# A change to a kernel

A Trainium2 kernel in raw Bass. Each change is traced through the code before it is run; then its result is given, and at the end why.

## The inputs

From the reference program:

~~~python
kernel_name = 'mk_gnn_preln_d4_gnn_r8_5c631a'
~~~

The reference program's inputs, by name, type and shape:

~~~text
x: float32 [12500, 64]
src: int32 [200000]
dst: int32 [200000]
edge_attr_64: float32 [200000, 64]
edge_weight: float32 [200000]
edge_weight_n2: float32 [200000]
L0_gnn_msg_W1: float32 [192, 64]
L0_gnn_msg_b1: float32 [64]
L0_gnn_msg_W2: float32 [64, 64]
L0_gnn_msg_b2: float32 [64]
L0_gnn_upd_W1: float32 [128, 64]
L0_gnn_upd_b1: float32 [64]
L0_gnn_upd_W2: float32 [64, 64]
L0_gnn_upd_b2: float32 [64]
L1_gnn_W: float32 [64, 64]
L1_gnn_b: float32 [64]
L1_gnn_deg_coeff: float32 [2]
L1_gnn_coeff_param: float32 [3]
L1_gnn_scale_param: float32 [1]
L2_gnn_W1_l: float32 [64, 64]
L2_gnn_b1_l: float32 [64]
L2_gnn_W1_r: float32 [64, 64]
L2_gnn_W2_l: float32 [64, 64]
L2_gnn_b2_l: float32 [64]
L2_gnn_W2_r: float32 [64, 64]
L3_gnn_attn_w: float32 [128, 1]
L3_gnn_lin_w: float32 [64, 128]
L3_gnn_lin_b: float32 [64]
~~~

## The kernel

This version passes the check below. Parts that the changes do not touch are left out, as marked.

~~~python
from contextlib import ExitStack
import concourse.bass as bass
from concourse import mybir
P = 128
D = 64
TPC = 8
CE = P * TPC
U = 8
LEAD = 4
HOTS = 4
KEPT = (2, 6)
KRING = 6
EARLY = (2, 3)
GT = 10
XG = 42
NEG = -1.0e30
BIG = 1.0e30
TOP = 96
SB = 256
TG = 30
# ... lines 21 to 23 left out
JP = TG // 2
# ... lines 25 to 33 left out
        self.sem, self.before = sem, 0
    def at(self, g):
        return self.before + g + 1
def gnn_kernel(nc, a, out):
    N, E = a["x"].shape[0], a["src"].shape[0]
    def loop(eng, start, end):
        return nc.Fori(start, end, engines=bass.OrderedEngineSet([eng.engine]), hint_back_edge=True)
    C = -(-E // CE)
    NG = -(-(N + P) // (2 * P * GT)) * 2
    NT = NG * GT
    NPAD = NT * P
# ... lines 45 to 49 left out
    NGR = -(-E // GE)
    NSB = -(-N // SB)
    TWICE_G = NGR * GE - E
    assert NGR % 2 and NSB % 2 and NSB // 2 == 24 and E >= GE
    with ExitStack() as ctx:
        def sb(name, shape, dt=F32):
            return ctx.enter_context(nc.sbuf_tensor(name, shape, dt))
        def sem(name):
            return ctx.enter_context(nc.semaphore(name))
# ... lines 59 to 73 left out
        soft = dram("soft", (NPAD, D + 2))
        kept_chunks = [c for c in range(C - 1) if c % U in KEPT]
        kept_rows = dram("kept_rows", (len(kept_chunks), P, TPC * D))
        soft_dst = dram("soft_dst", (NPAD, 1))
        X = sb("X", [P, NT, D])
        acc = sb("acc", [P, NPAD])
# ... lines 80 to 82 left out
        base_i = sb("base_i", [1, C], I32)
        rounds_i = sb("rounds_i", [1, 1], I32)
        ident = sb("ident", [P, P])
# ... lines 86 to 88 left out
        small = sb("small", [P, 32])
# ... lines 90 to 94 left out
        rounds2_i = sb("rounds2_i", [1, 1], I32)
        rounds3_i = sb("rounds3_i", [1, 1], I32)
        rebuild3_i = sb("rebuild3_i", [1, 1], I32)
        rebuild_i = sb("rebuild_i", [1, 1], I32)
        upper = sb("upper", [P, P], BF16)
        select = sb("select", [P, 2 * TG], BF16)
        before_j = sb("before_j", [TG, TG], BF16)
        ones30 = sb("ones30", [TG, P], BF16)
# ... lines 103 to 108 stand in the diff
        w_msg2 = sb("w_msg2", [D + 1, D])
        w_msg2T = sb("w_msg2T", [D, D + 1])
        w_fold = sb("w_fold", [D + 1, D + 1])
        w_upd2 = sb("w_upd2", [D + 1, D])
        w_att = sb("w_att", [D + 1, D])
        w_r1 = sb("w_r1", [D + 1, D])
        w_l1 = sb("w_l1", [D, D])
        w_r2 = sb("w_r2", [D + 1, D])
# ... lines 117 to 122 left out
        ps = ctx.enter_context(nc.psum_tensor("ps", [P, 8, 512], F32))
# ... lines 124 to 127 left out
        def hold(eng):
            eng.sem_inc(s_held, 1)
        def bc(v, shape):
            return v.broadcast_to(shape)
# ... lines 132 to 138 left out
        def by_edge(v, lo, n):
            return v[lo:lo + n * CE].rearrange("(c p j) -> p c j", p=P, j=TPC)
        s_z = sem("zeroed")
        with nc.Block() as block:
            W1, U1 = a["L0_gnn_msg_W1"], a["L0_gnn_upd_W1"]
            loads += [
                (X[:, 0:FULL, :], a["x"][0:FULL * P].rearrange("(t p) d -> p t d", p=P)),
                (X[0:TAIL, FULL, :], a["x"][FULL * P:N]),
# ... lines 147 to 168 left out
            def _(sp):
                sp.wait_ge(s_z, 4)
# ... lines 171 to 174 left out
            def _(act):
                act.wait_ge(s_z, 4)
                with nc.allow_non_contiguous_dma("columns of small weights"):
# ... lines 178 to 182 left out
            def _(pool):
                pool.memset(ident[:], 0.0).then_inc(s_i, 1)
                pool.memset(lower[:], 1.0).then_inc(s_i, 1)
                pool.iota(iota_f[:], [[1, P]], base=0, channel_multiplier=0, allow_small_or_imprecise_dtypes=True).then_inc(s_i, 1)
                pool.iota(trash[:], [[1, 1]], base=N, channel_multiplier=1, allow_small_or_imprecise_dtypes=True).then_inc(s_i, 1)
                pool.wait_ge(s_i, 4)
                pool.affine_select(out=ident[:], in_=ident[:], compare_op=ALU.not_equal, fill=1.0, base=0,
# ... lines 190 to 206 left out
            def _(dve):
                dve.memset(X[:, FULL:NT, :], 0.0).then_inc(s_z, 1)
                dve.memset(w_in[D:D + 1, 0:D], 0.0).then_inc(s_z, 1)
                dve.memset(w_own[D:D + 1, D:D + 2], 0.0).then_inc(s_z, 1)
                dve.memset(w_edge[:], 0.0).then_inc(s_z, 1)
                dve.memset(w_hm[:], 0.0).then_inc(s_z, 1)
                dve.memset(w_fold[:, D:D + 1], 0.0).then_inc(s_z, 1)
                dve.wait_ge(s_z, 6)
                dve.memset(w_hm[D:D + 1, D:D + 1], 1.0).then_inc(s_z, 1)
                dve.memset(w_fold[D:D + 1, D:D + 1], 1.0).then_inc(s_z, 1)
# ... lines 217 to 227 stand in the diff
        outs = [0, 0]
        keepN = keep[:].rearrange("p (t d) -> p t d", d=D)
        psT = ps[0:D, 0:3, :].rearrange("p b q -> p (b q)")
        SPAN, PB = 66, 7
        parts = [(b, PB * b, min(PB, GT - PB * b)) for b in range(-(-GT // PB))]
        FIRST, SECOND = 3, 5
        def tiles_of(b, n, lo, hi):
            return ps[:, b, 0:n * SPAN].rearrange("p (t m) -> p t m", m=SPAN)[:, :, lo:hi]
        def each(v, n=GT):
            return v.rearrange("p (t o) -> p t o", o=1).broadcast_to([P, n, D])
# ... lines 238 to 250 left out
        def phase(name, take, plan, rows, early=None, counting=None):
            with ExitStack() as scratch:
                used = []
                def pair(n, shape):
                    return [scratch.enter_context(nc.sbuf_tensor(f"{name}_{n}{k}", shape, F32)) for k in range(2)]
# ... lines 256 to 258 left out
                zN, zT, rN = (pair("zN", [P, GT, D]), pair("zT", [D + 1, GT * P]), pair("rN", [P, GT, D + 1])) if take == "msg" else (None,) * 3
                tN = pair("tN", [P, GT, D]) if take in (None, "sage1", "sage2", "soft") else None
                tS = pair("tS", [P, GT, 1])
                rest = rN if take == "msg" else xc
# ... lines 263 to 278 left out
                def store(k):
                    table, buf, cols, step, _ = rows[k]
                    def f(sp, g, s, turn):
                        after(sp, step, g)
                        hold(sp)
                        with nc.allow_non_contiguous_dma("a column of scores"):
                            sp.dma_start(node_rows(table, g), group_of(T, g)[:, :, 0:cols] if buf == "T" else src_of[buf][s][:, :, 0:cols]).then_inc(out_sem[k][s], 16)
# ... lines 286 to 530 left out
                if take in ("prop", "sage1", "sage2"):
                    @block.gpsimd
                    def _(pool):
                        for g in range(NG):
                            nodes = slice(g * (GT * P), (g + 1) * (GT * P))
                            if take != "prop":
                                after(pool, "sums", g)
                            done(pool.memset(acc[0:TOP, nodes], 0.0), "zeroed")
                            if take == "sage2":
                                done(pool.memset(acc[TOP:TOP + 1, nodes], NEG), "no_max")
            for k in range(len(rows)):
# ... lines 542 to 546 left out
        gathered = [sem(f"gathered{k}") for k in range(U)]
# ... lines 548 to 551 left out
        def zero_records():
            half = REC0 + 3300
            with nc.Block() as block:
                @block.vector
                def _(dve):
                    dve.memset(acc[:, REC0:half], 0.0).then_inc(s_acc0, 1)
                @block.gpsimd
                def _(pool):
                    pool.memset(acc[:, half:REC1], 0.0).then_inc(s_acc0, 1)
                    pool.memset(acc[:, DST0:DST1], 0.0).then_inc(s_acc0, 1)
        def move_bases(dve, to_start):
            if to_start:
                dve.tensor_copy(base_bc[:], base0[:]).then_inc(s_next, 1)
            else:
                dve.tensor_scalar(base_bc[:], base_bc[:], float(P), float(N), ALU.add, ALU.min).then_inc(s_next, 1)
            dve.drain()
# ... lines 568 to 574 stand in the diff
                kept_in = {h: scope.enter_context(nc.semaphore(f"{name}_kept{h}")) for h in kept}
                def buf(n, shape, dt=F32, k=2):
                    return [scope.enter_context(nc.sbuf_tensor(f"{name}_{n}{i}", shape, dt)) for i in range(k)]
# ... lines 578 to 584 stand in the diff
                    B[n] = buf(n, shape, dt, k)
                load_inc = 16 * ((win_table is not None) + edges)
                with nc.Block() as block:
                    @block.vector
                    def _(dve):
                        if "msg" in B:
                            for m in B["msg"]:
                                dve.memset(m[:, :, D:D + 1], 1.0).then_inc(s_const, 1)
                            n_const[0] += len(B["msg"])
                            dve.wait_ge(s_const, n_const[0])
                        move_bases(dve, True)
                rounds = nc.values_load(rounds_i[0:1, 0:1], min_val=1, max_val=NT)
                with nc.Fori(0, rounds) as r:
                    def at(c, back=0):
                        return c + (1 + U - back)
                    def chunks(eng, *stages):
                        def iteration(i, k, hi):
                            for lag, body in stages:
                                s = k - lag
                                if s < hi and not (isinstance(i, int) and i * U + s < 0):
                                    body((i * U) + s, s % U, i + (s // U + 1), isinstance(i, int) and i * U + s == C - 1)
                        for k in range(U):
                            iteration(0, k, U)
                        with loop(eng, 1, C // U) as i:
                            for k in range(U):
                                iteration(i, k, U)
                        for k in range(C % U + max(lag for lag, _ in stages)):
                            iteration(C // U, k, C % U)
                    def wait_gather(eng, h, turn):
                        if h in kept:
# ... lines 615 to 617 left out
                    def wait_loads(eng, h, turn):
                        eng.wait_ge(loaded[h % 2], turn * (U // 2 * load_inc) + (h // 2 + 1 - U // 2) * load_inc)
                    K = dict(S=S, B=B, at=at, rows_user=rows_user, oh_user=oh_user, wait_gather=wait_gather, wait_loads=wait_loads, chunks=chunks)
                    def run(eng, key):
                        chunks(eng, *[(lag, lambda c, h, turn, last, f=f: f(K, eng, c, h, turn)) for lag, f in programs[key]])
                    def gather(eng, c, h, turn):
                        if h in kept:
                            return
                        eng.wait_ge(S[rows_user], at(c, U))
                        eng.wait_ge(S["idx"], at(c))
                        hold(eng)
                        for j in range(TPC):
                            if j and j % 2 == 0:
                                user, back = paces[j // 2 - 1]
                                if not (isinstance(c, int) and at(c, back) <= 0):
                                    eng.wait_ge(S[user], at(c, back))
                                    hold(eng)
                            gather_tile(eng, h, j)
                    def gather_tile(eng, h, j):
                        eng.indirect_dma_start(B["G"][h][:, j, :], None, src_table, bass.IndirectOffsetOnAxis(
                            ap=B["idx"][h][:, j:j + 1], axis=0)).then_inc(gathered[h], 16)
                    with nc.Block() as block:
                        if load_inc:
                            @block.sync
                            def _(sp):
                                def body(c, h, turn, last):
                                    b = h % 2
                                    if win_table is not None:
                                        first = sp.value_load(base_i[0:1, bass.ds(c, 1)], min_val=0, max_val=N)
# ... lines 647 to 653 stand in the diff
                                        lo = E - CE if last else c * CE
                                        rows = a["edge_attr_64"][bass.ds(lo, CE), :].rearrange("(p j) d -> p j d", j=TPC)
                                        sp.dma_start(B["edge"][b][:], rows).then_inc(loaded[b], 16)
                                def load_kept(c, h, turn, last):
                                    if h in kept:
                                        sp.wait_ge(S[rows_user], at(c, U))
                                        hold(sp)
                                        q = (turn + -1) * len(kept) + kept.index(h)
                                        sp.dma_start(B["G"][h][:].rearrange("p j d -> p (j d)"), kept_rows[bass.ds(q, 1)].rearrange("o p n -> p (o n)")).then_inc(kept_in[h], 16)
# ... lines 663 to 667 left out
                        def _(dve):
                            for s in S.values():
                                dve.sem_inc(s, U)
                            run(dve, "dve")
                            dve.wait_ge(S[last_stage], at(C - 1))
# ... lines 673 to 679 left out
                    with nc.Block() as block:
                        @block.gpsimd
                        def _(eng):
                            landed = [(k not in kept) * (C // U + (k < C % U)) * (16 * TPC) for k in range(U)]
# ... lines 684 to 688 left out
                        def _(sp):
                            for s in [*S.values(), *loaded, *kept_in.values(), s_held]:
# ... lines 691 to 693 left out
        def wide(v, m):
            return v.rearrange("p (j o) -> p j o", o=1).broadcast_to([P, TPC, m])
        iota_all = iota_f[:].rearrange("p (o n) -> p o n", o=1).broadcast_to([P, TPC, P])
        banks = lambda b: ps[:, b:b + 2, :].rearrange("p b q -> p (b q)").rearrange("p (j n) -> p j n", n=P)
        def one_hot(K, dve, c, h, turn):
            S, B, at, b = K["S"], K["B"], K["at"], h % 2
            dve.tensor_scalar(B["drel"][b][:], cols_of(dstf, c), base_bc[:, bass.ds(c, 1)], None, ALU.subtract).then_inc(S["drel"], 1)
            dve.wait_ge(S[K["oh_user"]], at(c, HOTS))
            dve.wait_ge(S["drel"], at(c))
            dve.tensor_tensor(B["OH"][h % HOTS][:], iota_all, wide(B["drel"][b][:], P), ALU.is_equal).then_inc(S["oh"], 1)
        def copy_indices(K, act, c, h, turn):
            S, B, at = K["S"], K["B"], K["at"]
            act.wait_ge(S[K["rows_user"]], at(c, U))
            hold(act)
            act.activation(B["idx"][h][:], cols_of(srci, c), ACT.Copy).then_inc(S["idx"], 1)
        def turn_one_hot(K, pe, c, h, turn):
            S, B, at, b = K["S"], K["B"], K["at"], h % 2
            pe.wait_ge(S["oh"], at(c))
            pe.wait_ge(S["oht"], at(c, 1))
            for j in range(TPC):
                ins = pe.transpose(banks(0)[:, j, :], B["OH"][h % HOTS][:, j, :], ident[:])
            ins.then_inc(S["oh_turned"], 1)
        def take_one_hot(K, act, c, h, turn, user):
            S, B, at, b = K["S"], K["B"], K["at"], h % 2
            act.wait_ge(S["oh_turned"], at(c))
            act.wait_ge(S[user], at(c, 2))
            act.activation(B["OHT"][b][:], banks(0), ACT.Copy).then_inc(S["oht"], 1)
        def sum_by_node(K, pe, rows, m, c, h):
            S, B, at = K["S"], K["B"], K["at"]
            pe.wait_ge(S["acc"], at(c, 2))
            for j in range(TPC):
                ins = pe.matmul(ps[0:m, 6 + h % 2, 0:P], rows(j), B["OH"][h % HOTS][:, j, :], start=(j == 0), stop=(j == TPC - 1))
            ins.then_inc(S["sums"], 1)
        def add_sums(K, dve, m, c, h):
            S, at = K["S"], K["at"]
            first = dve.value_load(base_i[0:1, bass.ds(c, 1)], min_val=0, max_val=N)
            dve.wait_ge(S["sums"], at(c))
            dve.wait_ge(S["acc"], at(c, 1))
            w = acc[0:m, bass.ds(first, P)]
            dve.tensor_tensor(w, w, ps[0:m, 6 + h % 2, 0:P], ALU.add).then_inc(S["acc"], 1)
        def msg_dve_split(K, dve, c, h, turn):
# ... lines 735 to 738 left out
            dve.tensor_copy(hi, B["win"][b][:]).then_inc(S["wp_hi"], 1)
            dve.wait_ge(S["wp_hi"], at(c))
            dve.tensor_tensor(B["wrest"][b][:], B["win"][b][:], hi, ALU.subtract).then_inc(S["wp_rest"], 1)
# ... lines 742 to 744 left out
            dve.tensor_tensor(lo, B["wrest"][b][:], mid, ALU.subtract).then_inc(S["wp_lo"], 1)
        def msg_dve(K, dve, c, h, turn):
            S, B, at, b = K["S"], K["B"], K["at"], h % 2
            dve.wait_ge(S["pre"], at(c))
            dve.wait_ge(S["sums"], at(c, 2))
            K["wait_gather"](dve, h, turn)
            dve.tensor_tensor(B["msg"][b][:, :, 0:D], ps[:, 4 + b, :].rearrange("p (j d) -> p j d", d=D), B["G"][h][:], ALU.add).then_inc(S["summed"], 1)
        def msg_dve_add(K, dve, c, h, turn):
            add_sums(K, dve, D + 1, c, h)
        def msg_act_prep(K, act, c, h, turn):
# ... lines 755 to 757 left out
            act.activation(B["edgeT"][b][:], banks(2)[:, 0:TPC // 2, :], ACT.Copy).then_inc(S["edgeT"], 1)
        def msg_act(K, act, c, h, turn):
            S, B, at, b = K["S"], K["B"], K["at"], h % 2
            act.wait_ge(S["summed"], at(c))
            act.activation(B["msg"][b][:, :, 0:D], B["msg"][b][:, :, 0:D], ACT.Relu).then_inc(S["msg"], 1)
# ... lines 763 to 771 left out
        def msg_pe(K, pe, c, h, turn):
            S, B, at, b = K["S"], K["B"], K["at"], h % 2
            pe.wait_ge(S["edgeT"], at(c))
            pe.wait_ge(S["oht"], at(c))
# ... lines 776 to 784 left out
        def msg_pe_sum(K, pe, c, h, turn):
            S, B, at, b = K["S"], K["B"], K["at"], h % 2
            pe.wait_ge(S["msg"], at(c))
# ... lines 788 to 811 left out
        def group_setup():
            with ExitStack() as scope:
                def buf(n, shape, dt=F32):
                    return scope.enter_context(nc.sbuf_tensor("g_" + n, shape, dt))
                src_i, dst_i, ew, ew2, dst = g_src_i, g_dst_i, g_ew, g_ew2, g_dst
                src, blk, part, soft_p = (buf(n, [P, NGR, TG]) for n in ("src", "blk", "part", "softplus"))
# ... lines 818 to 820 left out
                with nc.Block() as block:
# ... lines 822 to 829 left out
                    def _(dve):
# ... lines 831 to 833 left out
                        dve.scalar_tensor_tensor(soft_p[:], ew2, -1.0, ew2, ALU.mult, ALU.min).then_inc(plus, 1)
# ... lines 835 to 837 left out
                        dve.tensor_scalar(part[:], src[:], 1.0 / SB, 0.5 / SB - 0.5, ALU.mult, ALU.add).then_inc(made, 1)
                        dve.wait_ge(made, 3)
                        dve.tensor_scalar(blk[:], part[:], ROUND, ROUND, ALU.add, ALU.subtract).then_inc(made, 1)
# ... lines 841 to 844 left out
                        dve.tensor_scalar(recs[:, :, 1, :], part[:], 1.0, None, ALU.add).then_inc(made, 1)
# ... lines 846 to 854 left out
                        dve.tensor_tensor(ew, ew, part[:], ALU.mult).then_inc(weighed, 1)
# ... lines 856 to 862 left out
                        dve.tensor_tensor(recs[:, :, 4, :], ew, recs[:, :, 3, :], ALU.subtract).then_inc(weighed, 1)
# ... lines 864 to 882 left out
                    def _(act):
                        act.wait_ge(plus, 1)
                        act.activation(soft_p[:], soft_p[:], ACT.Exp).then_inc(plus, 1)
                        act.wait_ge(plus, 2)
                        act.activation(soft_p[:], soft_p[:], ACT.Ln, bias=small[:, 1:2]).then_inc(plus, 1)
# ... lines 888 to 905 left out
        def clear_beside(pool):
            for lo, hi in ((0, REC0), (REC1 + TPC * D, KEPT0), (KEPT0 + 3 * TPC * D, DST0), (DST1 + 2 * TPC * D, NPAD)):
                pool.memset(acc[:, lo:hi], 0.0).then_inc(s_acc0, 1)
        def finish_kept(pool):
# ... lines 910 to 914 left out
            pool.memset(acc[:, REC1:REC1 + TPC * D], 0.0).then_inc(s_acc0, 1)
            pool.memset(acc[:, DST1:DST1 + 2 * TPC * D], 0.0).then_inc(s_acc0, 1)
            pool.memset(acc[:, KEPT0:KEPT0 + 3 * TPC * D], 0.0).then_inc(s_acc0, 1)
            pool.inc_swdge_sem(gathered[0:KRING], [n * (16 * TPC) for n in count], mode="sub")
        def build_slots(name, groups, depth, final):
            with ExitStack() as scope:
# ... lines 921 to 923 left out
                loaded = [scope.enter_context(nc.semaphore(f"{name}_loaded{k}")) for k in range(depth)]
                left = [scope.enter_context(nc.semaphore(f"{name}_left{k}")) for k in range(depth)]
                def buf(n, shape, dt=F32, k=depth):
                    return [scope.enter_context(nc.sbuf_tensor(f"{name}_{n}{i}", shape, dt)) for i in range(k)]
# ... lines 928 to 932 left out
                oh, carry, totS = buf("oh", [P, JP, NSB, 2], BF16), buf("carry", [TG, JP, NSB, 2], BF16), buf("totS", [TG, NSB, 2], BF16)
# ... lines 934 to 936 left out
                cols, ids, rows = buf("cols", [P, 2, NSB]), buf("ids", [P, 2 * NSB], BF16), buf("rows", [2 * NSB, P], BF16)
# ... lines 938 to 941 left out
                def at(g, back=0):
                    return g + (1 + depth - back)
# ... lines 944 to 961 left out
                def sp_body(sp, g, b, turn):
                    sp.wait_ge(S["fields"], at(g, depth))
                    hold(sp)
                    sp.dma_start(recb[b][:].rearrange("p k j -> p (k j)"), rec_b[bass.ds(g, 1)].rearrange("o p n -> p (o n)")).then_inc(loaded[b], 16)
                    sp.dma_start(recf[b][:], rec_f[bass.ds(g, 1)].rearrange("o p n -> p (o n)")).then_inc(loaded[b], 16)
                def sp_store(sp, g, b, turn):
                    sp.wait_ge(S["rows"], at(g))
                    sp.wait_ge(S["base"], at(g))
                    hold(sp)
                    sp.dma_start(srow[bass.ds(g, 1)].rearrange("o (s n) -> (o s) n", n=P), rows[b][0:NSB, :]).then_inc(left[b], 16)
                    sp.dma_start(pair_rows[:, 0, bass.ds(g * P, P)], rows[b][0:NSB, :]).then_inc(left[b], 16)
                    sp.dma_start(pair_rows[:, 1, bass.ds(g * P, P)], rows[b][NSB:2 * NSB, :]).then_inc(left[b], 16)
                    sp.dma_start(dcol[bass.ds(g, 1)].rearrange("o p n -> p (o n)"), cols[b][:, 0, :]).then_inc(left[b], 16)
                    sp.dma_start(bcol[:, bass.ds(g * NSB, NSB)], cols[b][:, 1, :]).then_inc(left[b], 16)
                def dve_body(dve, g, b, turn):
# ... lines 977 to 981 left out
                    else:
                        field, target = lambda k: recb[b][:, k, :], recf[b][:]
                        dve.wait_ge(loaded[b], (turn + 1) * 32)
                    dve.tensor_tensor(oh[b][:], iota_s[:], over_s(field(0), NSB), ALU.is_equal).then_inc(S["oh"], 1)
                    dve.tensor_scalar(dlo[b][:], target, gbase[:, bass.ds(g, 1)], -1.0, ALU.subtract, ALU.subtract).then_inc(S["dlo"], 1)
                    dve.tensor_scalar(t[b][:, 0, :], target, gbase[:, bass.ds(g, 1)], SB / 2 - 0.5, ALU.subtract, ALU.subtract).then_inc(S["off"], 1)
                    dve.wait_ge(S["routed"], at(g, depth))
                    dve.wait_ge(S["oh"], at(g))
# ... lines 990 to 993 left out
                    dve.tensor_tensor(carry[b][:], over_j(totS[b][:]), over_s(before_j[:], NSB), ALU.mult).then_inc(S["carry"], 1)
# ... lines 995 to 998 left out
                    dve.tensor_tensor(t[b][:, 1, :], t[b][:, 0, :], t[b][:, 0, :], ALU.mult).then_inc(S["inside"], 1)
                    dve.wait_ge(S["cnt"], at(g))
                    dve.tensor_tensor(flat(prod[b][:]).rearrange("p (k n) -> p k n", n=NB), ps[:, 1:4, 0:NB], flat(oh[b][:]).rearrange("p (k n) -> p k n", n=NB),
                                      ALU.mult).then_inc(S["prod"], 1)
# ... lines 1003 to 1006 left out
                    dve.tensor_scalar(t[b][:, 3, :], t[b][:, 2, :], gstate[:, 2:3], -1.0, ALU.subtract, ALU.subtract).then_inc(S["late"], 1)
# ... lines 1008 to 1176 left out
        STEPS, BATCH, RING = NSB // 2 + 1, 5, 5
# ... lines 1178 to 1181 left out
        def att_slots():
            with ExitStack() as scope:
# ... lines 1184 to 1194 left out
                with nc.Fori(0, rounds) as r:
                    with ExitStack() as inner:
                        def buf(n, shape, dt=F32, k=2):
                            return [inner.enter_context(nc.sbuf_tensor(f"att_{n}{i}", shape, dt)) for i in range(k)]
                        near = acc[:, 0:WIN // 2].bitcast(BF16).rearrange("p (g h k d) -> p g h k d", g=NGR, h=2, k=3)
                        left = acc[:, WIN // 2:NPAD]
                        RW = 2 * PC * P
                        rows = [left[:, k * (RW // 2):(k + 1) * (RW // 2)].bitcast(BF16).rearrange("p (f n) -> p f n", f=2) for k in range(2)]
# ... lines 1203 to 1210 left out
                        def sp_load(sp, i, s):
# ... lines 1212 to 1215 left out
                            if isinstance(i, int) and i == 0 and s < QS:
                                for g in range(q * PC, q * PC + m):
                                    first = sp.value_load(gbase_i[0:1, g:g + 1], min_val=0, max_val=N)
# ... lines 1219 to 1257 left out
                        def dve_v(dve, i, s):
# ... lines 1259 to 1262 left out
                            dve.tensor_tensor(V[s % 4][:, 0:m, :], C_[s % 4][:, 0:m, 0:D], w, ALU.mult).then_inc(S["v"], 1)
                        def dve_rest(dve, i, s):
# ... lines 1265 to 1267 left out
                            dve.tensor_tensor(v, v, Vp[s % 4][:, 0:m, 0:D], ALU.subtract).then_inc(S["rest"], 1)
                        def dve_lo(dve, i, s):
                            b, q, n, m = place(i, s)
                            dve.wait_ge(S["mid"], n + 1)
                            dve.tensor_tensor(Vp[s % 4][:, 0:m, 2 * D:3 * D], V[s % 4][:, 0:m, :], Vp[s % 4][:, 0:m, D:2 * D], ALU.subtract).then_inc(S["lo"], 1)
# ... lines 1273 to 1284 left out
                        def dve_dot(dve, i, s):
# ... lines 1286 to 1290 left out
                            dve.tensor_tensor(prod[:, 0:m, :], ps[:, s % 2, 0:m * W65].rearrange("p (c d) -> p c d", d=W65), C_[s % 4][:, 0:m, :], ALU.mult).then_inc(S["prod"], 1)
# ... lines 1292 to 1295 left out
                        def dve_weight(dve, i, s):
# ... lines 1297 to 1305 left out
                            dve.tensor_tensor(t[:, 3, 0:w], t[:, 1, 0:w], t[:, 2, 0:w], ALU.mult).then_inc(S["sim"], 1)
                            dve.wait_ge(S["sim"], p + 1)
                            dve.scalar_tensor_tensor(t[:, 4, 0:w], t[:, 3, 0:w], 0.0, mine[:, 0, :], ALU.max, ALU.mult).then_inc(S["pos"], 1)
                            dve.scalar_tensor_tensor(t[:, 5, 0:w], t[:, 3, 0:w], 0.0, mine[:, 1, :], ALU.min, ALU.mult).then_inc(S["neg"], 1)
# ... lines 1310 to 1391 left out
        def slot_sums(name):
            with ExitStack() as scope:
# ... lines 1394 to 1408 left out
                with nc.Fori(0, rounds) as r:
                    with ExitStack() as inner:
                        def buf(n, shape, dt=F32, k=2):
                            return [inner.enter_context(nc.sbuf_tensor(f"{name}_{n}{i}", shape, dt)) for i in range(k)]
                        rows, ohT = buf("rows", [P, 2 * BATCH * P], BF16, RING), buf("ohT", [P, 2, 2 * BATCH * P], BF16)
# ... lines 1414 to 1416 left out
                        G, red = buf("G", [P, 2, 3 * D], BF16, RING), buf("red", [P, 2, D])
# ... lines 1418 to 1420 left out
                        def sp_load(sp, i, s):
# ... lines 1422 to 1426 left out
                            if q % BATCH == 0:
# ... lines 1428 to 1430 left out
                                sp.dma_start(rows[ring][:, 0:w], srow[bass.ds(g, 1), 2 * q * P:2 * q * P + w].broadcast_to([P, w])).then_inc(rows_in[ring], 16)
# ... lines 1432 to 1454 left out
                        def dve_add(dve, i, s):
# ... lines 1456 to 1458 left out
                            first = dve.value_load(gbase_i[0:1, bass.ds(g, 1)], min_val=0, max_val=N)
# ... lines 1460 to 1470 left out
                        def dve_chunk(dve, i, s):
# ... lines 1472 to 1475 left out
                            dve.tensor_scalar(chunk_off[k][:], chunk_dst[:, bass.ds(n, 1), :].rearrange("p o j -> p (o j)"), base_bc[:, bass.ds(n + (C - XG), 1)], None, ALU.subtract).then_inc(S["coff"], 1)
# ... lines 1477 to 1480 left out
                        def dve_chunk_add(dve, i, s):
# ... lines 1482 to 1484 left out
                            first = dve.value_load(base_i[0:1, bass.ds(n + (C - XG), 1)], min_val=0, max_val=N)
# ... lines 1486 to 1504 left out
                        def act_take(act, i, s):
# ... lines 1506 to 1508 left out
                            act.activation(G[s % RING][:, 0:m, :], ps[:, s % RING, 0:m * 3 * D].rearrange("p (c n) -> p c n", c=m), ACT.Copy).then_inc(S["taken"], 1)
# ... lines 1510 to 1532 left out
                        def pe_turn(pe, i, s):
# ... lines 1534 to 1539 left out
                            hold(pe)
                            for half in range(2):
                                ins = pe.transpose(ps[0:D, 7, half * P:(half + 1) * P], red[s // STEPS][:, half, :], ident[:])
                            ins.then_inc(S["turned"], 1)
                        with nc.Block() as block:
                            @block.sync
                            def _(sp):
                                with nc.allow_non_contiguous_dma("rows for every partition"):
# ... lines 1548 to 1571 left out
                                for s in [*S.values(), *rows_in, *cols_in, s_held]:
                                    sp.sem_clear(s)
                    build_slots(name + "_next", rebuild, 1, False)
        def soft_act_prep(K, act, c, h, turn):
            S, B, at, b = K["S"], K["B"], K["at"], h % 2
            act.wait_ge(S["oh_turned"], at(c))
            act.wait_ge(S["top"], at(c, 2))
            act.activation(B["pen"][b][:], banks(0), ACT.Identity, bias=small[:, 8:9], scale=BIG)
            act.wait_ge(S["spread"], at(c, 2))
# ... lines 1581 to 1647 stand in the diff
            sp2 = ps[:, 4, 0:2 * TPC].rearrange("p (j k) -> p k j", k=2)
            K["wait_gather"](dve, h, turn)
            dve.wait_ge(S["spread"], at(c))
            dve.tensor_tensor(e[:, 0], G[:, :, D + 1], sp2[:, 0], ALU.add).then_inc(S["e1"], 1)
            dve.wait_ge(S["e1"], at(c))
            dve.scalar_tensor_tensor(e[:, 1], e[:, 0], 0.01, e[:, 0], ALU.mult, ALU.max).then_inc(S["e2"], 1)
            dve.wait_ge(S["e2"], at(c))
            dve.tensor_tensor(e[:, 2], e[:, 1], sp2[:, 1], ALU.subtract).then_inc(S["e3"], 1)
            dve.wait_ge(S["e3"], at(c))
            dve.tensor_scalar(e[:, 3], e[:, 2], 0.0, None, ALU.min).then_inc(S["e4"], 1)
        def soft_dve_msg(K, dve, c, h, turn):
            S, B, at, b = K["S"], K["B"], K["at"], h % 2
            dve.wait_ge(S["ex"], at(c))
            dve.wait_ge(S["sums"], at(c, 2))
            dve.tensor_tensor(B["msg"][b][:], B["G"][h][:, :, 0:D + 1], wide(B["e"][b][:, 4], D + 1), ALU.mult).then_inc(S["msg"], 1)
        def soft_dve_add(K, dve, c, h, turn):
            S, B, at, b = K["S"], K["B"], K["at"], h % 2
# ... lines 1665 to 1681 stand in the diff
                sp.dma_start(dst, src).then_inc(ld_index, 16)
        counts = ExitStack()
        count_s = counts.enter_context(nc.sbuf_tensor("count_s", [P, JP, NSB, 2], BF16))
        count_slot = counts.enter_context(nc.sbuf_tensor("count_slot", [P, JP, P, 2], BF16))
        s_counted = sem("counted")
        def count_tiles(pool):
            pool.iota(count_s[:], [[0, JP], [1, NSB], [0, 2]], base=0, channel_multiplier=0, allow_small_or_imprecise_dtypes=True).then_inc(s_counted, 1)
            pool.iota(count_slot[:], [[0, JP], [1, P], [0, 2]], base=1, channel_multiplier=0, allow_small_or_imprecise_dtypes=True).then_inc(s_counted, 1)
# ... lines 1690 to 1694 left out
        work = acc[:, 4 * C * TPC:]
# ... lines 1696 to 1700 left out
        with nc.Block() as block:
# ... lines 1702 to 1716 left out
            def _(dve):
# ... lines 1718 to 1724 left out
                dve.scalar_tensor_tensor(coef[:, 7:8], coef[:, 6:7], -1.0, coef[:, 6:7], ALU.mult, ALU.min).then_inc(c_v, 1)
                dve.tensor_reduce(coef[:, 8:9], coef[:, 2:5], AX, ALU.max).then_inc(c_v, 1)
                dve.wait_ge(c_v, 6)
                dve.tensor_scalar(coef[:, 2:5], coef[:, 2:5], coef[:, 8:9], None, ALU.subtract).then_inc(c_v, 1)
# ... lines 1729 to 1734 left out
                dve.tensor_scalar(coef[:, 10:13], coef[:, 10:13], coef[:, 9:10], coef[:, 6:7], ALU.mult, ALU.mult).then_inc(c_v, 1)
# ... lines 1736 to 1750 left out
                dve.tensor_tensor(hi_bc, hi_bc, base_bc[:], ALU.subtract).then_inc(c_v, 1)
                dve.tensor_copy(base0[:], base_bc[:])
                dve.tensor_copy(base_i[:], base_bc[0:1, :]).then_inc(c_v, 1)
                dve.wait_ge(c_v, 26)
                dve.tensor_reduce(small[:, 6:7], hi_bc, AX, ALU.max).then_inc(c_v, 1)
                dve.tensor_scalar(lim, iota_f[:, 0:NT], float(P), None, ALU.mult).then_inc(c_v, 1)
                dve.wait_ge(c_v, 28)
                dve.tensor_scalar(lim, lim, small[:, 6:7], None, ALU.is_le).then_inc(c_v, 1)
                dve.wait_ge(c_v, 29)
                dve.tensor_reduce(small[:, 7:8], lim, AX, ALU.add).then_inc(c_v, 1)
                dve.wait_ge(c_v, 30)
                dve.tensor_copy(rounds_i[:], small[0:1, 7:8]).then_inc(c_v, 1)
                dve.wait_ge(c_v, 31)
            @block.scalar
            def _(act):
                act.wait_ge(c_v, 7)
                act.activation(coef[:, 10:13], coef[:, 2:5], ACT.Exp).then_inc(c_a, 1)
                act.activation(coef[:, 7:8], coef[:, 7:8], ACT.Exp).then_inc(c_a, 1)
                act.wait_ge(c_a, 2)
                act.activation(coef[:, 7:8], coef[:, 7:8], ACT.Ln, bias=small[:, 1:2]).then_inc(c_a, 1)
            @block.tensor
            def _(pe):
# ... lines 1773 to 1777 left out
                pe.transpose(ps[0:D, 6, 0:D], w_lin[:, D:2 * D], ident[0:D, 0:D]).then_inc(c_p, 1)
# ... lines 1779 to 1787 left out
        edge_pass("msg", "drel oh idx oh_turned oht edge_turned edgeT wp_hi wp_rest wp_mid wp_lo pre summed msg sums acc", msg_src, D,
# ... lines 1789 to 1792 left out
                  rows_user="summed", win_user="wp_rest", win_table=msg_dst, wcols=D, edges=True, oht=BF16, kept=KEPT,
                  paces=(("sums", U), ("oh_turned", U - 3), ("pre", U - 2)))
# ... lines 1795 to 1797 left out
        phase("after_msg", "msg", {"v": [(4, "rest"), (2, "xc"), (1, "z"), (2, "var"), (2, "h"), (3, "wh"), (1, "x_msg"), (3, "norm2"), (4, "lo")],
                                   "a": [(2, "square"), (2, "std"), (0, "sums"), (2, "hT"), (1, "zT"), (4, "mid"), (3, "wh_square"), (3, "norm"), (3, "hi")],
# ... lines 1800 to 1806 left out
        first_edge = XG * GE - (C - XG) * CE
        whole, part = first_edge // CE, first_edge % CE // TPC
        assert XG % 2 == 0 and 0 <= first_edge and whole < XG and part % 32 == 0
        s_chunks, s_masked = sem("chunk_columns"), sem("chunks_masked")
        with nc.Block() as block:
# ... lines 1812 to 1817 left out
            def _(dve):
                dve.tensor_copy(chunk_iota[:], iota_f[:].rearrange("p (o n t) -> p o n t", o=1, t=1).broadcast_to([P, TPC // 2, P, 2])).then_inc(s_masked, 1)
# ... lines 1820 to 1822 left out
                if part:
                    dve.memset(chunk_dst[0:part, whole, :], -4.0 * P).then_inc(s_masked, 1)
# ... lines 1825 to 1829 left out
        phase("after_sage1", "sage1", {"v": [(1, "mean"), (2, "rest"), (2, "own"), (2, "lo")], "a": [(0, "sums"), (1, "hi"), (2, "mid"), (1, "hT")],
# ... lines 1831 to 1837 left out
        again = sem("edge_columns_again")
        with nc.Block() as block:
            @block.sync
            def _(sp):
                sp.dma_start(dstf[:].rearrange("p c j -> p (c j)"), dst_kept[:]).then_inc(again, 16)
                sp.dma_start(srci[:].rearrange("p c j -> p (c j)"), src_kept[:]).then_inc(again, 16)
                sp.wait_ge(again, 32)
        phase("after_sage2", "sage2", {"v": [(1, "mean"), (2, "xc"), (2, "var"), (3, "scores"), (2, "h")],
# ... lines 1846 to 1860 stand in the diff
        with nc.Block() as block:
            @block.sync
            def _(sp):
                sp.dma_start(out[0:FULL * P].rearrange("(t p) d -> p t d", p=P), X[:, 0:FULL, :]).then_inc(s_out, 16)
                sp.dma_start(out[FULL * P:N], X[0:TAIL, FULL, :]).then_inc(s_out, 16)
                sp.wait_ge(s_out, 32)
def kernel(**inputs):
    import numpy as _np
# ... lines 1869 to 1881 left out
~~~

## The check

Each version is built for the chip and then run in the instruction-level simulator with its race detector on. The run must end, and the outputs must be finite and agree with the reference within bounds. A version can fail by a data race, a semaphore race, a deadlock, NaN or inf, wrong values, a read of memory that it has not written, or a refusal by the build. The simulator fills memory that was never written with NaN and refuses most reads of bytes that still belong to an earlier tile.

## Change 1, to the kernel above

~~~diff
--- before.py
+++ after.py
@@ -103,6 +103,7 @@
         ident_b = sb("ident_b", [P, P], BF16)
         iota256 = sb("iota256", [P, SB], BF16)
         iota_p1 = sb("iota_p1", [P, 2])
+        ones65 = sb("ones65", [1, D + 1])
         w_in = sb("w_in", [D + 1, 3 * D])
         w_edge = sb("w_edge", [2 * D, 2 * D])
         w_upd1 = sb("w_upd1", [D, D])
@@ -217,11 +218,12 @@
                 dve.memset(small[:, 0:1], 1.0e-5).then_inc(s_z, 1)
                 dve.memset(small[:, 1:2], 1.0).then_inc(s_z, 1)
                 dve.memset(small[:, 8:9], -BIG).then_inc(s_z, 1)
+                dve.memset(ones65[:], 1.0).then_inc(s_z, 1)
                 dve.wait_ge(s_i, 6)
                 dve.tensor_copy(ident_b[:], ident[:]).then_inc(s_z, 1)
                 dve.memset(gstate[:], 0.0).then_inc(s_z, 1)
                 dve.memset(cmax[:], 0.0).then_inc(s_z, 1)
-                dve.wait_ge(s_z, 14)
+                dve.wait_ge(s_z, 15)
         steps = {}
         s_ones = sem("ones_row")
         out_sem = [[sem(f"rows_out{k}_{s}") for s in range(2)] for k in range(2)]
@@ -568,7 +570,7 @@
             dve.tensor_copy(base_i[:], base_bc[0:1, :]).then_inc(s_next, 1)
             dve.drain()
         def edge_pass(name, stages, src_table, cols, bufs, programs, rows_user, oh_user="sums", win_user="pre",
-                      last_stage="acc", win_table=None, wcols=0, edges=False, oht=F32, kept=(), paces=()):
+                      last_stage="acc", win_table=None, wcols=0, wroom=0, edges=False, oht=F32, kept=(), paces=()):
             with ExitStack() as scope:
                 S = {n: scope.enter_context(nc.semaphore(f"{name}_{n}")) for n in stages.split()}
                 loaded = [scope.enter_context(nc.semaphore(f"{name}_loaded{k}")) for k in range(2)]
@@ -578,7 +580,7 @@
                 B = {"G": buf("G", [P, TPC, cols], k=U), "idx": buf("idx", [P, TPC], I32, k=U),
                      "OH": buf("OH", [P, TPC, P], k=HOTS), "drel": buf("drel", [P, TPC])}
                 if win_table is not None:
-                    B["win"], B["OHT"] = buf("win", [P, wcols]), buf("OHT", [P, TPC, P], oht)
+                    B["win"], B["OHT"] = buf("win", [P, wcols + wroom]), buf("OHT", [P, TPC, P], oht)
                 if edges:
                     B["edge"] = buf("edge", [P, TPC, D])
                 for n, shape, dt, k in bufs:
@@ -647,7 +649,7 @@
                                         sp.wait_ge(S[win_user], at(c, 2))
                                         hold(sp)
                                         with nc.allow_non_contiguous_dma("a window's column"):
-                                            sp.dma_start(B["win"][b][:], win_table[bass.ds(first, P), 0:wcols]).then_inc(loaded[b], 16)
+                                            sp.dma_start(B["win"][b][:, 0:wcols], win_table[bass.ds(first, P), 0:wcols]).then_inc(loaded[b], 16)
                                     if edges:
                                         sp.wait_ge(S["edge_turned"], at(c, 2))
                                         hold(sp)
@@ -1581,67 +1583,68 @@
             act.activation(B["OHT"][b][:], banks(0), ACT.Copy).then_inc(S["oht"], 1)
         def soft_act_ratio(K, act, c, h, turn):
             S, B, at, b = K["S"], K["B"], K["at"], h % 2
-            act.wait_ge(S["em"], at(c))
-            act.activation(B["Q"][b][:, 0:TOP], B["q"][b][:, 7:8].broadcast_to([P, TOP]), ACT.Exp).then_inc(S["ratio"], 1)
+            act.wait_ge(S["less"], at(c))
+            act.activation(B["ab"][b][:], B["ab"][b][:], ACT.Exp).then_inc(S["ratio"], 1)
         def soft_act_ex(K, act, c, h, turn):
             S, B, at, b = K["S"], K["B"], K["at"], h % 2
             act.wait_ge(S["e4"], at(c))
             act.activation(B["e"][b][:, 4], B["e"][b][:, 3], ACT.Exp).then_inc(S["ex"], 1)
         def soft_pe_spread(K, pe, c, h, turn):
             S, B, at, b = K["S"], K["B"], K["at"], h % 2
-            pe.wait_ge(S["em"], at(c))
+            pe.wait_ge(S["peak"], at(c))
             pe.wait_ge(S["oht"], at(c))
             pe.wait_ge(S["e3"], at(c, 1))
             for j in range(TPC):
-                ins = pe.matmul(ps[:, 4, 2 * j:2 * j + 2], B["OHT"][b][:, j, :], B["em"][b][:], start=True, stop=True)
+                ins = pe.matmul(ps[:, 4, 2 * j:2 * j + 2], B["OHT"][b][:, j, :], B["win"][b][:], start=True, stop=True)
             ins.then_inc(S["spread"], 1)
+        def soft_pe_peaks(K, pe, c, h, turn):
+            S, B, at, b = K["S"], K["B"], K["at"], h % 2
+            pe.wait_ge(S["peak"], at(c))
+            pe.wait_ge(S["top_row"], at(c, 1))
+            pe.matmul(ps[0:TOP + 1, 5, b * P:(b + 1) * P], B["win"][b][:, 1:2].broadcast_to([P, TOP + 1]), ident[:], start=True, stop=True).then_inc(S["peaks"], 1)
         def soft_pe_scores(K, pe, c, h, turn):
             S, B, at, b = K["S"], K["B"], K["at"], h % 2
             K["wait_gather"](pe, h, turn)
             pe.wait_ge(S["top"], at(c, 1))
             for j in range(TPC):
-                pe.transpose(banks(2)[:, j, :], B["G"][h][:, j, D + 1:D + 2].broadcast_to([P, P]), ident[:])
-            pe.wait_ge(S["mrow"], at(c))
-            pe.wait_ge(S["top_row"], at(c, 1))
-            pe.matmul(ps[:, 5, 2 * P:2 * P + 1], B["mrow"][b][:], small[0:1, 1:2], start=True, stop=True).then_inc(S["old"], 1)
-        def soft_pe_rows(K, pe, c, h, turn):
+                ins = pe.transpose(banks(2)[:, j, :], B["G"][h][:, j, D + 1:D + 2].broadcast_to([P, P]), ident[:])
+            ins.then_inc(S["scores"], 1)
+        def ratios(b):
+            return ps[0:D + 1, 6 + b, P:3 * P]
+        def soft_pe_ratio(K, pe, c, h, turn):
             S, B, at, b = K["S"], K["B"], K["at"], h % 2
             pe.wait_ge(S["ratio"], at(c))
-            pe.wait_ge(S["scaled"], at(c, 2))
-            pe.matmul(ps[0:TOP + 1, 5, b * P:(b + 1) * P], B["Q"][b][:], ident[:], start=True, stop=True).then_inc(S["rows"], 1)
+            pe.wait_ge(S["acc"], at(c, 2))
+            pe.matmul(ratios(b), ones65[:], B["ab"][b][:], start=True, stop=True).then_inc(S["rows"], 1)
         def soft_pe_sum(K, pe, c, h, turn):
             pe.wait_ge(K["S"]["msg"], K["at"](c))
             sum_by_node(K, pe, lambda j: K["B"]["msg"][h % 2][:, j, :], D + 1, c, h)
-        def soft_dve_old(K, dve, c, h, turn):
-            S, B, at, b = K["S"], K["B"], K["at"], h % 2
-            first = dve.value_load(base_i[0:1, bass.ds(c, 1)], min_val=0, max_val=N)
-            dve.wait_ge(S["top_row"], at(c, 1))
-            dve.wait_ge(S["old"], at(c, 2))
-            hold(dve)
-            dve.tensor_copy(B["mrow"][b][:], acc[TOP:TOP + 1, bass.ds(first, P)]).then_inc(S["mrow"], 1)
         def soft_dve_top(K, dve, c, h, turn):
             S, B, at, b = K["S"], K["B"], K["at"], h % 2
-            q, em, t_dst = B["q"][b], B["em"][b], B["win"][b]
-            dve.wait_ge(S["old"], at(c))
+            q, win = B["q"][b], B["win"][b]
+            dve.wait_ge(S["scores"], at(c))
             dve.wait_ge(S["oht"], at(c))
             hold(dve)
             dve.tensor_tensor_reduce(B["junk"][0][:], two_banks(2), B["pen"][b].rearrange("p j n -> p (j n)"), 1.0, NEG, ALU.add, ALU.max,
-                                     q[:, 2:3]).then_inc(S["top"], 1)
-            dve.tensor_copy(q[:, 0:1], ps[:, 5, 2 * P:2 * P + 1])
+                                     q[:, 0:1]).then_inc(S["top"], 1)
+            K["wait_loads"](dve, h, turn)
             dve.wait_ge(S["top"], at(c))
-            dve.tensor_tensor(q[:, 1:2], ps[:, 5, 2 * P:2 * P + 1], q[:, 2:3], ALU.max).then_inc(S["new"], 1)
-            K["wait_loads"](dve, h, turn)
-            dve.wait_ge(S["new"], at(c))
+            dve.tensor_tensor(q[:, 1:2], q[:, 0:1], win[:, 0:1], ALU.add).then_inc(S["u"], 1)
+            dve.wait_ge(S["u"], at(c))
+            dve.scalar_tensor_tensor(win[:, 1:2], q[:, 1:2], 0.01, q[:, 1:2], ALU.mult, ALU.max).then_inc(S["peak"], 1)
+        def soft_dve_row(K, dve, c, h, turn):
+            S, B, at, b = K["S"], K["B"], K["at"], h % 2
+            first = dve.value_load(base_i[0:1, bass.ds(c, 1)], min_val=0, max_val=N)
+            best, peaks = acc[TOP:TOP + 1, bass.ds(first, P)], ps[TOP:TOP + 1, 5, b * P:(b + 1) * P]
+            dve.wait_ge(S["peaks"], at(c))
+            dve.wait_ge(S["top_row"], at(c, 1))
+            hold(dve)
+            dve.tensor_tensor(B["apart"][b][:], best, peaks, ALU.subtract).then_inc(S["apart"], 1)
+            dve.tensor_tensor(best, best, peaks, ALU.max).then_inc(S["top_row"], 1)
+            dve.wait_ge(S["apart"], at(c))
             dve.wait_ge(S["rows"], at(c, 2))
-            dve.tensor_copy(B["Q"][b][:, TOP:TOP + 1], q[:, 1:2])
-            dve.tensor_scalar(q[:, 3:5], q[:, 0:2], t_dst[:, 0:1], None, ALU.add).then_inc(S["u"], 1)
-            dve.wait_ge(S["u"], at(c))
-            dve.scalar_tensor_tensor(q[:, 5:7], q[:, 3:5], 0.01, q[:, 3:5], ALU.mult, ALU.max).then_inc(S["l"], 1)
-            dve.wait_ge(S["l"], at(c))
-            dve.wait_ge(S["spread"], at(c, 2))
-            dve.tensor_tensor(q[:, 7:8], q[:, 5:6], q[:, 6:7], ALU.subtract)
-            dve.tensor_copy(em[:, 0:1], t_dst[:, 0:1])
-            dve.tensor_copy(em[:, 1:2], q[:, 6:7]).then_inc(S["em"], 1)
+            dve.tensor_scalar(B["ab"][b][0:1, 0:P], B["apart"][b][:], 0.0, None, ALU.min)
+            dve.tensor_scalar(B["ab"][b][0:1, P:2 * P], B["apart"][b][:], -1.0, 0.0, ALU.mult, ALU.min).then_inc(S["less"], 1)
         def soft_dve_score(K, dve, c, h, turn):
             S, B, at, b = K["S"], K["B"], K["at"], h % 2
             e, G = B["e"][b], B["G"][h]
@@ -1665,17 +1668,15 @@
             first = dve.value_load(base_i[0:1, bass.ds(c, 1)], min_val=0, max_val=N)
             w = acc[0:D + 1, bass.ds(first, P)]
             dve.wait_ge(S["rows"], at(c))
+            dve.wait_ge(S["sums"], at(c))
             dve.wait_ge(S["acc"], at(c, 1))
-            dve.tensor_tensor(w, w, ps[0:D + 1, 5, b * P:(b + 1) * P], ALU.mult).then_inc(S["scaled"], 1)
-            dve.wait_ge(S["sums"], at(c))
+            dve.tensor_tensor(w, w, ratios(b)[:, 0:P], ALU.mult).then_inc(S["scaled"], 1)
+            dve.tensor_copy(B["part"][b][:], ratios(b)[:, P:2 * P]).then_inc(S["by"], 1)
+            dve.wait_ge(S["by"], at(c))
+            dve.tensor_tensor(B["part"][b][:], B["part"][b][:], ps[0:D + 1, 6 + b, 0:P], ALU.mult).then_inc(S["part"], 1)
             dve.wait_ge(S["scaled"], at(c))
-            dve.tensor_tensor(w, w, ps[0:D + 1, 6 + b, 0:P], ALU.add).then_inc(S["acc"], 1)
-        def soft_dve_row(K, dve, c, h, turn):
-            S, B, at, b = K["S"], K["B"], K["at"], h % 2
-            first = dve.value_load(base_i[0:1, bass.ds(c, 1)], min_val=0, max_val=N)
-            dve.wait_ge(S["rows"], at(c))
-            hold(dve)
-            dve.tensor_copy(acc[TOP:TOP + 1, bass.ds(first, P)], ps[TOP:TOP + 1, 5, b * P:(b + 1) * P]).then_inc(S["top_row"], 1)
+            dve.wait_ge(S["part"], at(c))
+            dve.tensor_tensor(w, w, B["part"][b][:], ALU.add).then_inc(S["acc"], 1)
         two_banks = lambda b: ps[:, b:b + 2, :].rearrange("p b q -> p (b q)")
         def load_indices(sp):
             for dst, src in index_loads:
@@ -1846,15 +1847,14 @@
                                        "a": [(0, "sums"), (2, "square"), (2, "std"), (2, "hT")],
                                        "p": [(1, "mean"), (3, "own"), (2, "turned")]},
               [(soft, "hN", D + 2, "row", 3), (soft_dst, "tS", 1, "row", 3)])
-        edge_pass("soft", "drel oh idx oh_turned oht mrow old top new u l em ratio spread rows e1 e2 e3 e4 ex msg scaled top_row sums acc",
+        edge_pass("soft", "drel oh idx oh_turned oht scores top u peak peaks apart top_row less ratio rows spread e1 e2 e3 e4 ex msg scaled by part sums acc",
                   soft, D + 2,
-                  [("msg", [P, TPC, D + 1], F32, 2), ("q", [P, 8], F32, 2), ("e", [P, 5, TPC], F32, 2), ("em", [P, 2], F32, 2),
-                   ("mrow", [1, P], F32, 2), ("Q", [P, TOP + 1], F32, 2), ("pen", [P, TPC, P], F32, 2), ("junk", [P, CE], F32, 1)],
-                  {"dve": [(LEAD + 1, soft_dve_old), (LEAD, one_hot), (LEAD + 2, soft_dve_score), (LEAD + 1, soft_dve_top), (LEAD + 2, soft_dve_msg),
-                           (LEAD + 3, soft_dve_add), (LEAD + 1, soft_dve_row)],
-                   "act": [(0, copy_indices), (LEAD + 2, soft_act_ex), (LEAD, soft_act_prep), (LEAD + 1, soft_act_ratio)],
-                   "pe": [(LEAD + 2, soft_pe_spread), (LEAD + 1, soft_pe_scores), (LEAD, turn_one_hot), (LEAD + 3, soft_pe_sum), (LEAD + 1, soft_pe_rows)]},
-                  rows_user="msg", win_user="em", win_table=soft_dst, wcols=1, paces=(("spread", U - 2), ("oh_turned", U - 4), ("sums", U - 1)))
+                  [("msg", [P, TPC, D + 1], F32, 2), ("q", [P, 2], F32, 2), ("e", [P, 5, TPC], F32, 2), ("apart", [1, P], F32, 2),
+                   ("ab", [1, 2 * P], F32, 2), ("part", [D + 1, P], F32, 2), ("pen", [P, TPC, P], F32, 2), ("junk", [P, CE], F32, 1)],
+                  {"dve": [(LEAD, one_hot), (LEAD + 2, soft_dve_score), (LEAD + 1, soft_dve_top), (LEAD + 2, soft_dve_row), (LEAD + 2, soft_dve_msg), (LEAD + 3, soft_dve_add)],
+                   "act": [(0, copy_indices), (LEAD + 2, soft_act_ex), (LEAD, soft_act_prep), (LEAD + 2, soft_act_ratio)],
+                   "pe": [(LEAD + 2, soft_pe_spread), (LEAD + 2, soft_pe_peaks), (LEAD + 1, soft_pe_scores), (LEAD, turn_one_hot), (LEAD + 3, soft_pe_ratio), (LEAD + 3, soft_pe_sum)]},
+                  rows_user="msg", win_user="peaks", win_table=soft_dst, wcols=1, wroom=1, paces=(("spread", U - 2), ("oh_turned", U - 4), ("sums", U - 1)))
         edge_cols.close()
         phase("leave", "soft", {"v": [(1, "soft")], "a": [(0, "sums")], "p": [(1, "mean")]}, [])
         s_out = sem("out")
~~~

### Trace

1. The hunks, in order.
- New `ones65`, [1, 65] fp32, permanent, 260 bytes per partition.
- Its memset increments `s_z`; the last wait goes from 14 to 15.
- `edge_pass` gains `wroom`; `win` becomes [P, wcols + wroom]; the window DMA writes columns 0:wcols only.
- `soft_act_ratio` takes the Exp of `ab` in place.
- `soft_pe_spread` reads `win` instead of `em`. `soft_pe_peaks` is new, in bank 5. `soft_pe_scores` loses the old-max matmul. `soft_pe_ratio` writes columns P:3P of bank 6+b.
- `soft_dve_old` is removed; top, row and add are rewritten with `peak`, `apart`, `less`, `by` and `part`.
- The call changes stages, buffers, lags, and `win_user` to "peaks".

2. Startup count. Six increments come before `dve.wait_ge(s_z, 6)`, two after it, three for `small`, one for `ones65`, then `ident_b`, `gstate` and `cmax`: 15. The increments that the early waits for 4 and 6 count lie before the new memset in DVE order. The count agrees.

3. Names. Each semaphore used (scores, top, u, peak, peaks, apart, top_row, less, ratio, rows, spread, by, part and the rest) stands in the stage string. There are 27 stages against 25 before. The total cannot be formed from the printed lines. `mrow`, `em`, `Q`, `old`, `new` and `l` have no reader left in the changed functions.

4. `win` lifetime. Does SP overwrite `win[b]` while `spread` still reads it? SP waits `S["peaks"]` at(c, 2), that is peaks(c-2). On PE, `soft_pe_spread` and `soft_pe_peaks` both have lag LEAD+2 with spread first, so spread(c-2) is issued before peaks(c-2). The Trainium skill's tensor engine page states that matmuls start and complete in program order, so peaks(c-2) covers spread(c-2). DVE's reads in top(c-2) precede peak(c-2), for which peaks waits.

5. Column 1 of `win` is written by DVE at peak(c). It could overtake PE's reads of chunk c-2, but `K["wait_loads"]` comes before it, and load c was issued only after peaks(c-2). Column 1 has a writer before both PE readers: each waits `peak` at(c), and column 0 is landed through the same chain. No NaN byte is read. The DMA and DVE write disjoint bytes.

6. Deadlock, at iteration k. DVE runs one_hot(k-4), score(k-6), top(k-5), row(k-6), msg(k-6), add(k-7). PE runs spread(k-6), peaks(k-6), scores(k-5), turn(k-4), ratio(k-7), sum(k-7). ACT runs indices(k), ex(k-6), prep(k-4), ratio(k-6).
- score(k-6) needs spread(k-6), first in PE's iteration. That needs peak(k-6) from DVE k-1, oht(k-6) from ACT k-2 and e3(k-7) from DVE k-1.
- peaks(k-6) needs top_row(k-7), from DVE k-1.
- top(k-5) needs scores(k-5), behind only those two, and oht(k-5) from ACT k-1.
- row(k-6) needs peaks(k-6) and rows(k-8), from PE k-1.
- ACT ratio(k-6) needs less(k-6), from DVE row in iteration k. The prep(k-4) ahead of it needs oh_turned(k-4), which needs oh(k-4), DVE's first work in iteration k.
- add(k-7) needs rows(k-7), which needs ACT ratio(k-7) of iteration k-1 and acc(k-9), and sums(k-7), which needs msg(k-7) of DVE k-1.
- one_hot(k-4) needs sums(k-8), from PE k-1.
Every edge points backwards in iteration or to an earlier place, so no cycle appears.

7. First and last trips. With U = 8, each semaphore starts at 8. Chunk 0 needs 9 from its producers, while at(0, 1) = 8 and at(0, 2) = 7 pass at once. The tail runs extra k up to the greatest lag, 7, so add(C-1) is reached and DVE waits for acc(C-1). Pacing: gather(c) waits spread(c-6), oh_turned(c-4) and sums(c-7), all of PE iteration c, which needs only gather(c-5) and earlier.

8. Bank 5. PE writes peaks(c) after top_row(c-1). DVE reads `peaks` twice, for `apart` and then for `top_row`, both after peaks(c). The skill says the VectorE queue is strict FIFO; `apart` precedes `top_row` there, and DVE itself waits `apart` afterwards. The in-place `best` update, which itself reads and overwrites the same view, follows the reading subtraction on that queue, with no wait between the two. The next chunk's read of overlapping `best` waits `top_row` at(c, 1).

9. Banks 6 and 7. `sum_by_node` uses columns 0:128 and the ratio uses 128:384, within 512. Could the start flag of one damage the other? Ratio(c) is issued before the whole sum group of c, with none of its matmuls inside that group. The first sum matmul clears written bits of the bank but not data, as the skill's PSUM page says, so the ratio values remain. Both writers wait acc(c-2), after the last DVE read of that bank. DVE add waits both `rows` and `sums` before it reads, so PE is not writing the bank meanwhile.

10. Banks 0 to 4. turn(c) waits oht(c-1), behind ACT's `pen` read. scores(c) waits top(c-1). spread(c) waits e3(c-1), the last reader of bank 4's columns.

11. Buffers. `ab[b]` is rewritten after rows(c-2), PE's last read. The first half has no increment but precedes `less` on DVE, and ACT waits `less`. `apart`, `part` and `q` are DVE only; their reads after writes wait `apart`, `by`, `part`, `top` and `u`. `pen` waits top(c-2) and OHT waits spread(c-2). `G` is released by msg(c-8); its PE reader finished before top(c-8), as DVE waited `scores`.

12. Operands. K = 1 in the ratio matmul: `ones65` [1, 65] and `ab` [1, 256] both at partition 0, giving [65, 256] in one bank. The peaks matmul has a broadcast stationary [128, 97] and `ident`, giving 97 partitions with each peak along the row; DVE reads row 96. Each DVE instruction has at most one PSUM tensor, and `best` and `peaks` both start at 96. `part` times PSUM mixes SBUF and PSUM at partition 0.

13. Values. With d = best - peak, the old sum takes exp(min(d, 0)) and the new takes exp(min(-d, 0)), right for the new maximum. A node without edges in the chunk: q = -1e30, and the leaky step gives -1e28. Against an initial -1e30, d is about -0.99e30, so the factor is 0 on a zero sum and 1 on zero sums. If a later true peak x comes, exp(-1e28 - x) is 0 on 0. If x came earlier, d is about 1e28, old factor 1, new factor 0. All finite. The messages subtract this chunk's own peak from `win` column 1, consistent with the new factor. Edges outside the window see spread 0, are capped at 0 before Exp, and their one-hot row is zero.

14. Space. Removed in this pass: q 64 + em 16 + mrow 1024 + Q 776 = 1880 bytes. Added: q 16 + apart 1024 + ab 2048 + part 1024 + 8 for `win` = 4120, with 260 permanent. The growth is about 2.5 KB here and 260 bytes elsewhere. The total cannot be formed, since many allocations are left out.

15. Weighing. No race, cycle or value fault was found. The riskiest new access is the window DMA into `win[b]` while spread could still be reading it; `sp.wait_ge(S[win_user], at(c, 2))` with peaks behind spread on PE closes it. What remains open is SBUF room and the semaphore count. The forecast is that the version passes.

Verdict before the run: it passes the check (chance of passing: 84 in 100).

### Result

The version passed the check.

## Why change 1 passed

A near version failed with a data race:

~~~text
PsumBankConflict: PSUM bank conflict (core 0): DVE READ(ps) and the earlier PE WRITE(ps) both use PSUM bank 5, partitions 96-127, and nothing orders them: the earlier instruction is PE instruction #75190 and engine DVE is only synchronized with PE instructions through #75173.
Prior Instruction I-30720 :  PE Matmult wait:S[soft_top_row]>=8 out=[dt.float32@ps_set+2688:[[4096, 97], [1, 128]]] in=[dt.float32@ident_set:[[128, 128], [1, 128]], dt.float32@soft_win1_set+1:[[2, 128], [0, 97]]] start_tensor_calc=True stop_tensor_calc=True tile_size=(128, 128) tile_position=(0, 0)  update:S[soft_peaks]++1
[cut]
~~~

From that version to this one (the hunks that bear on the fault; one other is left out):

~~~diff
--- before.py
+++ after.py
@@ -1601,5 +1601,5 @@
             S, B, at, b = K["S"], K["B"], K["at"], h % 2
             pe.wait_ge(S["peak"], at(c))
-            pe.wait_ge(S["top_row"], at(c, 2))
+            pe.wait_ge(S["top_row"], at(c, 1))
             pe.matmul(ps[0:TOP + 1, 5, b * P:(b + 1) * P], B["win"][b][:, 1:2].broadcast_to([P, TOP + 1]), ident[:], start=True, stop=True).then_inc(S["peaks"], 1)
         def soft_pe_scores(K, pe, c, h, turn):
@@ -1611,9 +1611,9 @@
             ins.then_inc(S["scores"], 1)
         def ratios(b):
-            return ps[0:D + 1, 4 + b, 2 * P:4 * P]
+            return ps[0:D + 1, 6 + b, P:3 * P]
         def soft_pe_ratio(K, pe, c, h, turn):
             S, B, at, b = K["S"], K["B"], K["at"], h % 2
             pe.wait_ge(S["ratio"], at(c))
-            pe.wait_ge(S["part"], at(c, 2))
+            pe.wait_ge(S["acc"], at(c, 2))
             pe.matmul(ratios(b), ones65[:], B["ab"][b][:], start=True, stop=True).then_inc(S["rows"], 1)
         def soft_pe_sum(K, pe, c, h, turn):
@@ -1669,13 +1669,13 @@
             w = acc[0:D + 1, bass.ds(first, P)]
             dve.wait_ge(S["rows"], at(c))
+            dve.wait_ge(S["sums"], at(c))
             dve.wait_ge(S["acc"], at(c, 1))
             dve.tensor_tensor(w, w, ratios(b)[:, 0:P], ALU.mult).then_inc(S["scaled"], 1)
-            dve.tensor_copy(B["by"][b][:], ratios(b)[:, P:2 * P]).then_inc(S["by"], 1)
-            dve.wait_ge(S["sums"], at(c))
+            dve.tensor_copy(B["part"][b][:], ratios(b)[:, P:2 * P]).then_inc(S["by"], 1)
             dve.wait_ge(S["by"], at(c))
-            dve.tensor_tensor(B["by"][b][:], B["by"][b][:], ps[0:D + 1, 6 + b, 0:P], ALU.mult).then_inc(S["part"], 1)
+            dve.tensor_tensor(B["part"][b][:], B["part"][b][:], ps[0:D + 1, 6 + b, 0:P], ALU.mult).then_inc(S["part"], 1)
             dve.wait_ge(S["scaled"], at(c))
             dve.wait_ge(S["part"], at(c))
-            dve.tensor_tensor(w, w, B["by"][b][:], ALU.add).then_inc(S["acc"], 1)
+            dve.tensor_tensor(w, w, B["part"][b][:], ALU.add).then_inc(S["acc"], 1)
         two_banks = lambda b: ps[:, b:b + 2, :].rearrange("p b q -> p (b q)")
         def load_indices(sp):
~~~

The tightest place is PSUM bank 5. `soft_pe_peaks` writes its columns 0:128 or 128:256 by parity, and `soft_dve_row` reads row `TOP` there. Different columns do not separate them: the PSUM page guards by bank and 32-partition quadrant.

The line that keeps it right is `pe.wait_ge(S["top_row"], at(c, 1))`. DVE's last read of `peaks` for c-1 increments `top_row`, and its FIFO queue puts the `apart` read before it.

The near version waited `at(c, 2)`. Its message shows the wait `>=8`, and 1 + 9 - 2 = 8 gives chunk 1. Offset 2688 = 5*512 + 128 is column 128 of bank 5, where the odd chunks' peaks start. The blamed DVE read in partitions 96-127 is likely chunk 0's row read. `ratios` spans only partitions 0 to 64, so it is not the read named. In this version chunk 1 waits for 9.

The near version also kept `ratios(1)` in bank 5. A later `peaks` write could likely meet `add`'s read there (not run separately). Moving them to `6 + b` leaves bank 5 to peaks. The new neighbour is the sum group of the same chunk, so `dve.wait_ge(S["sums"], at(c))` now precedes the first ratio read, and both PE writers wait for `acc` of c-2.

On a chip. No chip run of this version is shown, and a pass in the simulator leaves that open.

The trace in hindsight. The forecast was right. Step 8 decided it for bank 5 ("PE writes peaks(c) after top_row(c-1)"), and step 9 did so for banks 6 and 7, where `add` waits for both `rows` and `sums`.

Step 14 is false in one number: "about 2.5 KB here" should be 4120 - 1880 = 2240 bytes. Only with the 260 bytes of `ones65` does the growth reach 2500.

Step 15 chose the window DMA as the riskiest access. That place is closed as step 4 says, but the near version broke in bank 5.

Steps 3 and 14 left the semaphore total and the SBUF room open, because allocations are left out. The pass settles both for this build. The recounts of 27 against 25 stages and of 15 `s_z` increments hold.

To carry over. When a change puts two parities or two kinds of result into one PSUM bank, check that each PE write waits for the other engine's last read anywhere in that bank and quadrant, one chunk back if the parities share a bank. Check too that a DVE read waits for every PE write issued to that bank beside it.
